# A change to a kernel

A Trainium2 kernel in Tile for eight cores. Each change is traced through the code before it is run; then its result is given, and at the end why.

## The inputs

From the reference program:

~~~python
kernel_name = 'mk_adj_resnorm_d2_adj_r2_5b0937'
~~~

The reference program's inputs, by name, type and shape, before any split over the cores:

~~~text
x: bfloat16 [16, 512, 128]
adj: bfloat16 [512, 512]
L0_gnn_W1: bfloat16 [256, 128]
L0_gnn_b1: bfloat16 [256]
L0_gnn_g1: bfloat16 [256]
L0_gnn_be1: bfloat16 [256]
L0_gnn_W2: bfloat16 [128, 256]
L0_gnn_b2: bfloat16 [128]
L0_gnn_g2: bfloat16 [128]
L0_gnn_be2: bfloat16 [128]
L1_gnn_alpha_train: bfloat16 [512]
L1_gnn_w: bfloat16 [128, 128]
L1_gnn_d: bfloat16 [128]
L1_gnn_fc_in_w: bfloat16 [128, 128]
L1_gnn_fc_in_b: bfloat16 [128]
~~~

## The kernel

This version passes the check below.

~~~python
import concourse.bass as bass
import concourse.tile as tile
from concourse import mybir
from concourse.kernels.custom_comms.operand import DstId, get_peer_info, remote_transfer
from concourse.libnrt import ArmIdentity
from math import comb
BF = mybir.dt.bfloat16
F32 = mybir.dt.float32
ALU = mybir.AluOpType
ACT = mybir.ActivationFunctionType
AX = mybir.AxisListType
EPS = 1e-5
DT = 0.125
SH = 0.125
GROUPS = [list(range(8))]
BY_LOGICAL = {ArmIdentity(k, n=128).logical: ArmIdentity(k, n=128).pa for k in range(128)}
def input_shard_spec():
    return {"x": (("core_a", "core_b", "hbm"), None, None)}
def kernel(tc, ins, outs):
    nc = tc.nc
    out = outs[0]
    V, S, P, T = nc.vector, nc.scalar, nc.gpsimd, nc.tensor
    with tc.sbuf_pool(name="c", bufs=1) as sb, tc.psum_pool(name="pm", bufs=8) as pm:
        def st(shape, dt, name):
            return sb.tile(shape, dt, name=name)
        def bank(nm, dt=F32):
            return pm.tile([128, 512 if dt == F32 else 1024], dt, name=nm, tag="bank")
        wn = st([128, 128], BF, "wn")
        vec = st([8, 128], BF, "vec")
        al = st([128, 4], BF, "al")
        A = st([128, 4, 512], BF, "A")
        X = st([128, 2, 512], BF, "X")
        w1n = st([128, 2, 128], BF, "w1n")
        w2n = st([128, 256], BF, "w2n")
        fcw = st([128, 128], BF, "fcw")
        ident = st([128, 128], BF, "ident")
        ident2 = st([128, 128], BF, "ident2")
        dI = st([128, 128], BF, "dI")
        ones = st([128, 128], BF, "ones")
        mones = st([128, 1], BF, "mones")
        Cb = st([128, 128], BF, "Cb")
        ex1 = st([128, 2, 3], F32, "ex1")
        ex2 = st([128, 3], F32, "ex2")
        ev1 = st([128, 8, 6], F32, "ev1")
        ev2 = st([128, 8, 3], F32, "ev2")
        GX2 = st([128, 8, 4, 64], BF, "GX2")
        GX3 = st([128, 8, 4, 64], BF, "GX3")
        G3 = st([128, 4, 512], BF, "G3")
        GM = st([128, 8, 9, 16], BF, "GM")
        every = [st([128, 8, 512], BF, f"every{b}") for b in range(2)]
        pid = nc.tensor.partition_id()
        pidp = nc.gpsimd.partition_id()
        PQ = st([128, 272], BF, "PQ")
        coefs = sorted({comb(k, j) for k in range(8) for j in range(k + 1)})
        sid = {c: st([128, 128], BF, f"sid{c}") for c in coefs + [9]}
        fcs = {c: st([128, 128], BF, f"fcs{c}") for c in sorted({comb(8, j) for j in range(9)})}
        with tc.collective(replica_groups=GROUPS, shared_outs=[ev1[:], ev2[:], GX2[:], GX3[:], GM[:], every[0][:], every[1][:]], sems=11) as cc, \
                tc.manual_schedule():
            S.preload_act_table_set("abs_reciprocal_sqrt_and_small")
            adj = ins["adj"].rearrange("(p k) m -> p k m", k=4)
            nc.sync.dma_start(A[:, 0:2, :], adj[:, 0:2, :])
            nc.scalar.dma_start(A[:, 2:4, :], adj[:, 2:4, :])
            nc.sync.dma_start(al[:], ins["L1_gnn_alpha_train"].rearrange("(p k) -> p k", k=4))
            nc.sync.dma_start(X[:], ins["x"].rearrange("b (p k) d -> p b (k d)", k=4))
            nc.sync.dma_start(w1n[:], ins["L0_gnn_W1"].rearrange("(c p) d -> p c d", c=2))
            nc.sync.dma_start(wn[:], ins["L1_gnn_w"][:, :])
            nc.sync.dma_start(vec[4:5, :], ins["L1_gnn_d"][:].unsqueeze(0))
            nc.sync.dma_start(vec[0:2, :], ins["L0_gnn_g1"].rearrange("(c p) -> c p", c=2))
            nc.sync.dma_start(vec[2:4, :], ins["L0_gnn_be1"].rearrange("(c p) -> c p", c=2))
            nc.sync.dma_start(vec[5:6, :], ins["L1_gnn_fc_in_b"][:].unsqueeze(0))
            nc.sync.dma_start(vec[6:7, :], ins["L0_gnn_g2"][:].unsqueeze(0))
            nc.sync.dma_start(vec[7:8, :], ins["L0_gnn_be2"][:].unsqueeze(0))
            V.memset(ones[:], 1.0)
            V.memset(mones[:], -1.0)
            mask = st([128, 128, 6], BF, "mask")
            V.memset(mask[:], 1.0)
            V.memset(ex1[:], 1.0)
            V.memset(ex2[:], 1.0)
            eps = st([128, 1], F32, "eps")
            V.memset(eps[:], EPS)
            re = st([128, 4], F32, "re")
            V.memset(re[:], 0.36787944117144233)
            P.affine_select(out=ident[:], in_=ones[:], compare_op=ALU.is_equal, fill=0.0, base=0,
                            pattern=[[-1, 128]], channel_multiplier=1)
            nc.gpsimd.dma_start(fcw[:], ins["L1_gnn_fc_in_w"][:, :])
            nc.gpsimd.dma_start(w2n[:], ins["L0_gnn_W2"][:, :])
            pid16 = pidp * 16
            wide = ones[:].unsqueeze(1).to_broadcast([128, 4, 128])
            def warm(n, nm, half=False):
                wb = bank(nm)
                for _ in range(n):
                    T.matmul(wb[:], lhsT=ones[:], rhs=wide, start=True, stop=True)
                if half:
                    T.matmul(wb[:, 0:256], lhsT=ones[:], rhs=wide[:, 0:2, :], start=True, stop=True)
            warm(5, "w0", True)
            A4 = A[:].rearrange("p k (q j) -> p k j q", j=4)
            rs = st([128, 4], F32, "rs")
            junkA = st([128, 512], BF, "junkA")
            Ad = st([128, 4, 128], BF, "Ad")
            dps = bank("dps")
            ats = [bank(f"at{j}", BF) for j in range(4)]
            V.tensor_scalar(Cb[:], ident[:], 1.0 / 128, None, ALU.subtract)
            V.tensor_scalar(mask[:, :, 3], ident[:], -1.0, 1.0, ALU.mult, ALU.add)
            V.tensor_scalar(dI[:], ident[:], -1.0, None, ALU.mult)
            V.tensor_scalar(ident2[:], ident[:], 2.0, None, ALU.mult)
            sl = list(sid)
            for c in sl[:10]:
                V.tensor_scalar(sid[c][:], Cb[:], DT * c, None, ALU.mult)
            junkV = st([128, 512], BF, "junkV")
            for k in (0, 2):
                P.affine_select(out=Ad[:, k, :], in_=A4[:, k, k, :], compare_op=ALU.is_equal, fill=0.0, base=0,
                                pattern=[[-1, 128]], channel_multiplier=1)
                S.activation(junkA[:], A[:, k, :], ACT.Copy, accum_out=rs[:, k:k + 1])
                V.tensor_tensor_reduce(junkV[:].rearrange("p (q j) -> p q j", j=4), A[:, k + 1, :].rearrange("p (q j) -> p q j", j=4),
                                       mask[:, :, 2 - k:6 - k], 1.0, 0.0, ALU.mult, ALU.add, rs[:, k + 1:k + 2])
            first = [True]
            def colsum(k):
                for j in range(4):
                    T.matmul(dps[:, j:j + 1], lhsT=A4[:, k, j, :], rhs=ones[:, 0:1], start=first[0], stop=False,
                             skip_group_check=True)
                    first[0] = False
            def tposeA(j, k):
                T.transpose(ats[j][:, k * 128:(k + 1) * 128], A4[:, k, j, :], ident[:])
            for k in range(2):
                colsum(k)
            for j, k in ((0, 0), (0, 1), (1, 0), (1, 1), (2, 0)):
                tposeA(j, k)
            for k in range(2, 4):
                colsum(k)
            tposeA(0, 2)
            for j in range(4):
                if j % 2 == 0:
                    T.matmul(dps[:, j:j + 1], lhsT=Ad[:, j, :], rhs=mones[:], start=False, stop=True, skip_group_check=True)
            for j in range(4):
                for k in range((3, 2, 1, 0)[j], 4):
                    tposeA(j, k)
            deg = st([128, 4], F32, "deg")
            dinv = st([128, 4], F32, "dinv")
            V.scalar_tensor_tensor(deg[:], dps[:, 0:4], 1.0, rs[:, 0:4], ALU.add, ALU.add)
            ab = st([128, 4], F32, "ab")
            S.activation(dinv[:], deg[:], ACT.Abs_reciprocal_sqrt)
            AT = st([128, 4, 512], BF, "AT")
            Xs = st([128, 2, 4, 128], BF, "Xs")
            Xv = X[:].rearrange("p b (k d) -> p b k d", k=4)
            dR = st([128, 4, 128], BF, "dR")
            def xs(E, b, k):
                E.tensor_scalar(Xs[:, b, k, :], Xv[:, b, k, :], dinv[:, k:k + 1], None, ALU.mult)
            def unself(k):
                P.tensor_tensor(A4[:, k, k, :], A4[:, k, k, :], ident[:], ALU.subtract)
            P.tensor_tensor(ab[:], re[:], al[:], ALU.pow)
            for k in range(2):
                S.activation(dR[:, k, :], ident[:], ACT.Copy, scale=dinv[:, k:k + 1])
            for j in range(2):
                V.tensor_copy(AT[:, j, :], ats[j][:, 0:512])
                xs(V, 0, j)
            for k in range(2, 4):
                V.tensor_scalar(dR[:, k, :], ident[:], dinv[:, k:k + 1], None, ALU.mult)
            xs(V, 0, 2)
            xs(P, 0, 3)
            V.tensor_copy(AT[:, 2, :], ats[2][:, 0:512])
            S.copy(AT[:, 3, :], ats[3][:, 0:512])
            for k in range(2):
                xs(P, 1, k)
            xs(V, 1, 2)
            V.tensor_scalar(ab[:], ab[:], 1.0, 2.0 / DT, ALU.add, ALU.mult)
            xs(V, 1, 3)
            V.reciprocal(ab[:], ab[:])
            G = st([128, 4, 512], BF, "G")
            G4 = G[:].rearrange("p k (q j) -> p k j q", j=4)
            for k in (0, 2, 1, 3):
                unself(k)
            drow = st([128, 512], F32, "drow")
            aggT = st([128, 2, 512], BF, "aggT")
            wT = st([128, 128], BF, "wT")
            w1T = st([128, 256], BF, "w1T")
            tp = bank("tp", BF)
            T.transpose(tp[:, 256:384], w1n[:, 0, :], ident[:])
            T.transpose(tp[:, 384:512], w1n[:, 1, :], ident[:])
            agg = [bank("agg0")]
            def agg_id(b, js=range(4)):
                for j in js:
                    T.matmul(agg[b][:, j * 128:(j + 1) * 128], lhsT=Xs[:, b, j, :], rhs=ident[:],
                             start=(j == 0), stop=False, skip_group_check=True)
            def agg_mm(b, j, stop=None):
                T.matmul(agg[b][:], lhsT=Xs[:, b, j, :], rhs=AT[:, j, :], start=False, stop=(j == 3) if stop is None else stop, skip_group_check=True)
            drp = bank("drp")
            for j in range(2):
                agg_id(0, (j,))
                agg_mm(0, j)
            T.matmul(drp[:], lhsT=ones[:], rhs=dR[:].rearrange("p k q -> p (k q)"), start=True, stop=True)
            T.transpose(tp[:, 0:128], wn[:], ident[:])
            agg_id(0, range(2, 4))
            agg_mm(0, 3, False)
            agg_mm(0, 2, True)
            S.copy(drow[:], drp[:])
            S.copy(w1T[:], tp[:, 256:512])
            for k in range(2):
                S.activation(G[:, k, :], A[:, k, :], ACT.Copy, scale=ab[:, k:k + 1])
            asum = st([128, 2], F32, "asum")
            ahl = st([128, 2], BF, "ahl")
            def scale_agg(b):
                V.tensor_tensor_reduce(aggT[:, b, :], agg[b][:], drow[:], 1.0, 0.0, ALU.mult, ALU.add, asum[:, b:b + 1])
            fm = st([128, 1], F32, "fm")
            fb = st([128, 1], F32, "fb")
            scale_agg(0)
            V.tensor_scalar(G[:, 2, :], A[:, 2, :], ab[:, 2:3], None, ALU.mult)
            agg.append(bank("agg1"))
            agg_id(1)
            for j in range(4):
                agg_mm(1, j)
            h1 = {}
            bs = st([128, 2, 2, 6], F32, "bs")
            def do_w1(b):
                for c in range(2):
                    h1[c, b] = bank(f"h1{c}{b}")
                    T.matmul(h1[c, b][:], lhsT=w1T[:, c * 128:(c + 1) * 128], rhs=aggT[:, b, :], start=True, stop=True)
            do_w1(0)
            tv = bank("tv", BF)
            T.transpose(tv[:, 0:8], vec[:], ident[0:8, 0:8])
            T.transpose(tv[:, 512:640], w2n[:, 0:128], ident[:])
            T.transpose(tv[:, 640:768], w2n[:, 128:256], ident[:])
            scale_agg(1)
            vc = st([128, 8], F32, "vc")
            ssq = st([128, 2], F32, "ssq")
            junk1 = st([128, 512], BF, "junk1")
            m2 = st([128, 1], F32, "m2")
            S.activation(junk1[:], h1[0, 0][:], ACT.Square, scale=1.0 / 32, accum_out=ssq[:, 0:1])
            S.copy(vc[:], tv[:, 0:8])
            S.copy(wT[:], tp[:, 0:128])
            dc = st([128, 1], F32, "dc")
            wTd = st([128, 128], BF, "wTd")
            do_w1(1)
            V.bn_stats(bs[:, 1, 0, :], h1[1, 0][:])
            P.tensor_copy(PQ[:, 0:16], Cb[:, bass.ds(pid16, 16)])
            P.tensor_tensor(asum[:, 0:1], asum[:, 0:1], asum[:, 1:2], ALU.add)
            P.tensor_copy(ahl[:, 0:1], asum[:, 0:1])
            P.tensor_tensor(ahl[:, 1:2], asum[:, 0:1], ahl[:, 0:1], ALU.subtract)
            P.tensor_scalar(dc[:], vc[:, 4:5], 0.0, 1.0, ALU.max, ALU.min)
            P.tensor_scalar(wTd[:], wT[:], dc[:], None, ALU.mult)
            smp = bank("smp")
            T.matmul(smp[:, 0:1], lhsT=w1T[:, 0:128], rhs=ahl[:, 0:1], start=True, stop=False)
            T.matmul(smp[:, 0:1], lhsT=w1T[:, 0:128], rhs=ahl[:, 1:2], start=False, stop=True)
            S.activation(junk1[:], h1[0, 1][:], ACT.Square, scale=1.0 / 32, accum_out=ssq[:, 1:2])
            S.activation(ex1[:, 0, 1:2], smp[:, 0:1], ACT.Copy, scale=1.0 / 1024)
            S.activation(m2[:], smp[:, 0:1], ACT.Square, scale=1.0 / 1024)
            xtp = bank("xtp", BF)
            for b in range(2):
                for k in range(4):
                    T.transpose(xtp[:, b * 512 + k * 128:b * 512 + (k + 1) * 128], Xv[:, b, k, :], ident[:])
            V.tensor_reduce(fm[:], fcw[:], AX.X, ALU.add)
            V.bn_stats(bs[:, 1, 1, :], h1[1, 1][:])
            V.scalar_tensor_tensor(ex1[:, 0, 2:3], ssq[:, 0:1], ssq[:, 1:2], m2[:], ALU.add, ALU.subtract)
            V.bn_aggr(ex1[:, 1, 1:3], bs[:, 1].rearrange("p b s -> p (b s)"))
            inc1 = cc.remote_dma_broadcast_einops(ev1[:], ex1[:].rearrange("p c s -> p (c s)"),
                                                  remote_sem=cc.sems[0], repeat="R p f -> S p R f")
            cc.wait_inc(cc.sems[0], inc1, acquire=[ev1[:]])
            wp = bank("wp")
            T.matmul(wp[:, 0:128], lhsT=wT[:], rhs=wTd[:], start=True, stop=False)
            T.matmul(wp[:, 0:128], lhsT=ident[:], rhs=dI[:], start=False, stop=True)
            D = st([128, 128], BF, "D")
            V.tensor_scalar(G[:, 3, :], A[:, 3, :], ab[:, 3:4], None, ALU.mult)
            hs = st([128, 2, 2, 512], BF, "hs")
            for c in range(2):
                S.activation(hs[:, c, c, :], h1[c, c][:], ACT.Copy, scale=vc[:, c:c + 1])
            V.tensor_scalar(hs[:, 1, 0, :], h1[1, 0][:], vc[:, 1:2], None, ALU.mult)
            S.activation(D[:], wp[:, 0:128], ACT.Copy, scale=DT)
            xT = st([128, 2, 512], BF, "xT")
            def evac_xT(b):
                S.activation(xT[:, b, :], xtp[:, b * 512:(b + 1) * 512], ACT.Identity, bias=vc[:, 7:8])
            evac_xT(0)
            GT = st([128, 4, 512], BF, "GT")
            gs = st([128, 2, 4, 64], BF, "gs")
            gts = [bank(f"gt{h}", BF) for h in range(2)]
            def tposeG(h):
                for jj in range(2):
                    for k in range(4):
                        o = jj * 512 + k * 128
                        T.transpose(gts[h][:, o:o + 128], G4[:, k, h * 2 + jj, :], ident[:])
            def evac_GT(h):
                S.copy(GT[:, 2 * h:2 * h + 2, :].rearrange("p j n -> p (j n)"), gts[h][:])
            tposeG(0)
            tposeG(1)
            warm(1, "w3")
            D2 = st([128, 128], BF, "D2")
            D4 = PQ[:, 64:192]
            def Pk(k):
                o = 16 * k if k < 4 else 128 + 16 * k
                return PQ[:, o:o + 16]
            P.tensor_scalar(fb[:], vc[:, 5:6], 1.0 / SH, None, ALU.mult)
            P.tensor_tensor(fm[:], fb[:], fm[:], ALU.subtract)
            P.tensor_scalar(fm[:], fm[:], 1.0 / 128, None, ALU.mult)
            for c in fcs:
                P.tensor_scalar(fcs[c][:], fcw[:], fm[:], float(c), ALU.add, ALU.mult)
            for c in sl[10:]:
                P.tensor_scalar(sid[c][:], Cb[:], DT * c, None, ALU.mult)
            def gpow(i):
                gp = bank(f"gp{i}")
                for j in range(4):
                    for k in range(4):
                        rhs = GT[:, k, bass.ds(pid * 64, 64)] if i == 0 else gs[:, 0, k, :]
                        T.matmul(gp[:, j * 64:(j + 1) * 64], lhsT=G4[:, k, j, :], rhs=rhs, start=(k == 0), stop=(k == 3))
                return gp
            p1 = wp
            T.matmul(p1[:, 144:160], lhsT=ident[:], rhs=Pk(0), start=True, stop=False, skip_group_check=True)
            T.matmul(p1[:, 144:160], lhsT=D[:], rhs=Pk(0), start=False, stop=True, skip_group_check=True)
            T.matmul(p1[:, 160:288], lhsT=ident2[:], rhs=D[:], start=False, stop=False, skip_group_check=True)
            T.matmul(p1[:, 160:288], lhsT=D[:], rhs=D[:], start=False, stop=True, skip_group_check=True)
            warm(2, "w4")
            mv1 = st([128, 2, 2], F32, "mv1")
            bv1 = st([128, 2], F32, "bv1")
            rs1 = st([128, 2], F32, "rs1")
            mg1 = st([128, 2], F32, "mg1")
            u1 = st([128, 2], F32, "u1")
            for c in range(2):
                V.bn_aggr(mv1[:, c, :], ev1[:, :, 3 * c:3 * c + 3])
            S.activation(rs1[:], mv1[:, :, 1], ACT.Abs_reciprocal_sqrt, bias=eps[:])
            V.tensor_tensor(mg1[:], mv1[:, :, 0], vc[:, 0:2], ALU.mult)
            V.scalar_tensor_tensor(bv1[:], mv1[:, :, 1], EPS, vc[:, 2:4], ALU.add, ALU.mult)
            for c in range(2):
                V.scalar_tensor_tensor(u1[:, c:c + 1], bv1[:, c:c + 1], rs1[:, c:c + 1], mg1[:, c:c + 1], ALU.mult, ALU.subtract)
            hT = st([128, 2, 2, 512], BF, "hT")
            w2s = st([128, 256], BF, "w2s")
            o2 = {}
            bs2 = st([128, 2, 6], F32, "bs2")
            def relu(c, b):
                if (c, b) == (0, 1):
                    S.activation(hT[:, c, b, :], h1[c, b][:], ACT.Relu, bias=u1[:, c:c + 1], scale=vc[:, c:c + 1])
                else:
                    V.tensor_scalar(hT[:, c, b, :], hs[:, c, b, :], u1[:, c:c + 1], 0.0, ALU.add, ALU.max)
            def do_w2(b):
                o2[b] = bank(f"o2{b}")
                for c in (b, 1 - b):
                    T.matmul(o2[b][:], lhsT=w2s[:, c * 128:(c + 1) * 128], rhs=hT[:, c, b, :], start=(c == b), stop=(c != b))
            for c in range(2):
                S.activation(w2s[:, c * 128:(c + 1) * 128], tv[:, 512 + c * 128:640 + c * 128], ACT.Copy, scale=rs1[:, c:c + 1])
            relu(0, 0)
            relu(1, 0)
            relu(1, 1)
            relu(0, 1)
            V.tensor_copy(GT[:, 3, :], gts[1][:, 512:1024])
            do_w2(0)
            do_w2(1)
            S.copy(Pk(1), p1[:, 144:160])
            S.copy(D2[:], p1[:, 160:288])
            p2 = bank("p2")
            T.matmul(p2[:, 0:32], lhsT=ident[:], rhs=PQ[:, 0:32], start=True, stop=False, skip_group_check=True)
            T.matmul(p2[:, 0:32], lhsT=D2[:], rhs=PQ[:, 0:32], start=False, stop=True, skip_group_check=True)
            T.matmul(p2[:, 32:160], lhsT=ident2[:], rhs=D2[:], start=False, stop=False, skip_group_check=True)
            T.matmul(p2[:, 32:160], lhsT=D2[:], rhs=D2[:], start=False, stop=True, skip_group_check=True)
            evac_GT(0)
            S.copy(GT[:, 2, :], gts[1][:, 0:512])
            S.copy(PQ[:, 32:192], p2[:, 0:160])
            evac_xT(1)
            gp0 = gpow(0)
            p3 = bank("p3")
            T.matmul(p3[:, 0:64], lhsT=ident[:], rhs=PQ[:, 0:64], start=True, stop=False)
            T.matmul(p3[:, 0:64], lhsT=D4, rhs=PQ[:, 0:64], start=False, stop=True)
            S.copy(PQ[:, 192:256], p3[:, 0:64])
            z = {}
            for b in range(2):
                for h in range(2):
                    z[b, h] = bank(f"z{b}{h}")
            def zx(b):
                for k in range(4):
                    T.matmul(z[b, k // 2][:, (k % 2) * 128:(k % 2 + 1) * 128], lhsT=xT[:, b, k * 128:(k + 1) * 128], rhs=Cb[:],
                             start=(k % 2 == 0), stop=False, skip_group_check=True)
            zx(0)
            zx(1)
            mp = bank("mp")
            def do_M(js):
                for j in js:
                    o = mp[:, j * 16:(j + 1) * 16]
                    for q in range(0, 8 - j):
                        cq = comb(q + j, j)
                        if j == 0 and q == 0:
                            cq = 9
                        T.matmul(o, lhsT=sid[cq][:], rhs=Pk(q), start=False, stop=False, skip_group_check=True)
                    T.matmul(o, lhsT=fcs[comb(8, j)][:], rhs=Pk(8 - j), start=(j == 8), stop=True, skip_group_check=True)
            p4 = bank("p4")
            T.matmul(p4[:, 0:16], lhsT=ident[:], rhs=Pk(4), start=True, stop=False)
            T.matmul(p4[:, 0:16], lhsT=D4, rhs=Pk(4), start=False, stop=True)
            do_M(range(8, 2, -1))
            V.bn_stats(bs2[:, 0, :], o2[0][:])
            V.bn_stats(bs2[:, 1, :], o2[1][:])
            V.bn_aggr(ex2[:, 1:3], bs2[:].rearrange("p b s -> p (b s)"))
            inc2 = cc.remote_dma_broadcast_einops(ev2[:], ex2[:], remote_sem=cc.sems[1], repeat="R p f -> S p R f")
            cc.wait_inc(cc.sems[1], inc2, acquire=[ev2[:]])
            os2 = st([128, 2, 512], BF, "os2")
            V.tensor_scalar(os2[:, 0, :], o2[0][:], vc[:, 6:7], None, ALU.mult)
            def Mf(j):
                return GM[:, :, j, :]
            mv2 = st([128, 2], F32, "mv2")
            s2 = st([128, 1], F32, "s2")
            mg2 = st([128, 1], F32, "mg2")
            V.bn_aggr(mv2[:], ev2[:])
            V.tensor_tensor(mg2[:], mv2[:, 0:1], vc[:, 6:7], ALU.mult)
            S.activation(s2[:], mv2[:, 1:2], ACT.Abs_reciprocal_sqrt, bias=eps[:])
            S.activation(os2[:, 1, :], o2[1][:], ACT.Copy, scale=vc[:, 6:7])
            S.copy(gs[:, 0, :, :].rearrange("p j c -> p (j c)"), gp0[:, 0:256])
            incg2 = cc.remote_dma_broadcast_einops(GX2[:].rearrange("p r j c -> p r (j c)"), gs[:, 0].rearrange("p j c -> p (j c)"),
                                                   remote_sem=cc.sems[2], repeat="R p f -> S p R f")
            cc.wait_inc(cc.sems[2], incg2, acquire=[GX2[:]])
            S.copy(Pk(8), p4[:, 0:16])
            oT = st([128, 2, 512], BF, "oT")
            def do_oT(b):
                V.tensor_scalar(oT[:, b, :], os2[:, b, :], mg2[:], None, ALU.subtract)
            do_oT(0)
            Cs = st([128, 128], BF, "Cs")
            V.tensor_scalar(Cs[:], Cb[:], s2[:], None, ALU.mult)
            def do_z(b):
                for k in range(4):
                    T.matmul(z[b, k // 2][:, (k % 2) * 128:(k % 2 + 1) * 128], lhsT=oT[:, b, k * 128:(k + 1) * 128], rhs=Cs[:],
                             start=False, stop=True, skip_group_check=True)
            def ln_stats(zd, za, ss, b6, ja):
                nd, na = len(zd), len(za)
                for g in range(max(nd, na)):
                    if g < nd:
                        V.bn_stats(b6[:, g, :], zd[g])
                    if g < na:
                        S.activation(ja[:], za[g], ACT.Square, scale=128 ** -0.5, accum_out=ss[:, nd + g, 1:2])
            def ln_aggr(nd, ss, b6):
                for g in range(nd):
                    V.bn_aggr(ss[:, g, :], b6[:, g, :])
            def blk(t, i):
                return t[:, i * 128:(i + 1) * 128]
            y = st([128, 2, 4, 128], BF, "y")
            do_z(0)
            gp1 = gpow(1)
            do_M((2, 1, 0))
            ssa = [st([128, 4, 2], F32, f"ssa{b}") for b in range(2)]
            b6a = [st([128, 2, 6], F32, f"b6a{b}") for b in range(2)]
            ja0 = st([128, 128], BF, "ja0")
            def a_stats(b, dve=True, act=True):
                ln_stats([blk(z[b, 0], i) for i in range(2) if dve], [blk(z[b, 1], i) for i in range(2) if act],
                         ssa[b] if dve else ssa[b][:, 2:4, :], b6a[b], ja0)
            def a_norm(b):
                for k in range(2):
                    V.tensor_scalar(y[:, b, k, :], blk(z[b, 0], k), ssa[b][:, k, 1:2], SH, ALU.mult, ALU.add)
                    S.activation(y[:, b, k + 2, :], blk(z[b, 1], k), ACT.Copy, bias=SH, scale=ssa[b][:, k + 2, 1:2])
            a_stats(0)
            ln_aggr(2, ssa[0], b6a[0])
            S.activation(ssa[0][:, :, 1], ssa[0][:, :, 1], ACT.Abs_reciprocal_sqrt, bias=eps[:])
            do_oT(1)
            do_z(1)
            a_norm(0)
            a_stats(1, act=False)
            ln_aggr(2, ssa[1], b6a[1])
            Ms = st([128, 144], BF, "Ms")
            S.copy(Ms[:], mp[:, 0:144])
            incm = cc.remote_dma_broadcast_einops(GM[:].rearrange("p r j e -> p r (j e)"), Ms[:],
                                                  remote_sem=cc.sems[10], repeat="R p f -> S p R f")
            cc.wait_inc(cc.sems[10], incm, acquire=[GM[:]])
            a_stats(1, dve=False)
            S.copy(gs[:, 1, :, :].rearrange("p j c -> p (j c)"), gp1[:, 0:256])
            incg3 = cc.remote_dma_broadcast_einops(GX3[:].rearrange("p r j c -> p r (j c)"), gs[:, 1].rearrange("p j c -> p (j c)"),
                                                   remote_sem=cc.sems[3], repeat="R p f -> S p R f")
            cc.wait_inc(cc.sems[3], incg3, acquire=[GX3[:]])
            S.activation(ssa[1][:, :, 1], ssa[1][:, :, 1], ACT.Abs_reciprocal_sqrt, bias=eps[:])
            a_norm(1)
            U = st([128, 3, 2, 512], BF, "U")
            def do_u(i, b):
                up = bank(f"u{i}{b}")
                for j in (0, 2, 1, 3):
                    rhs = GT[:, j, :] if i == 1 else GX2[:, :, j, :]
                    T.matmul(up[:], lhsT=y[:, b, j, :], rhs=rhs, start=(j == 0), stop=(j == 3))
                if i == 1:
                    V.tensor_copy(U[:, i, b, :], up[:])
                else:
                    S.copy(U[:, i, b, :], up[:])
            def do_yT(b):
                yp = bank(f"yp{b}", BF)
                for k in range(4):
                    T.transpose(yp[:, k * 128:(k + 1) * 128], y[:, b, k, :], ident[:])
                V.tensor_copy(U[:, 0, b, :], yp[:, 0:512])
            Zp = {}
            Zs = {}
            def reg(stage, b, k):
                if (stage, b) == (0, 1):
                    return blk(Zp[stage, b, k], 0)
                return blk(Zp[stage, b, k // 2], k % 2)
            def do_m(stage, b, ks=range(4), ii=range(3)):
                own = (stage, b) == (0, 1)
                for k in ks:
                    if ii[0] == 0 and (own or k % 2 == 0):
                        Zp[stage, b, k if own else k // 2] = bank(f"Z{stage}{b}{k}")
                for i in ii:
                    for k in ks:
                        T.matmul(reg(stage, b, k), lhsT=U[:, i, b, k * 128:(k + 1) * 128], rhs=Mf(3 * stage + i),
                                 start=((own or k % 2 == 0) and i == 0), stop=(stage == 2 and i == 2), skip_group_check=True)
            def do_app(stage, b, ks=range(4)):
                for k in ks:
                    for j in range(4):
                        T.matmul(reg(stage, b, k), lhsT=G3[:, j, k * 128:(k + 1) * 128], rhs=Zs[stage + 1, b][:, j, :], start=False, stop=(j == 3),
                                 skip_group_check=True)
            def evac(stage, b):
                zs = Zs[stage, b] = st([128, 4, 128], BF, f"Zs{stage}{b}")
                V.tensor_copy(zs[:, 0:2, :].rearrange("p k e -> p (k e)"), Zp[stage, b, 0][:, 0:256])
                S.copy(zs[:, 2:4, :].rearrange("p k e -> p (k e)"), Zp[stage, b, 1][:, 0:256])
            o_sb = [st([128, 4, 128], BF, f"o_sb{b}") for b in range(2)]
            ov = out.rearrange("(r b) (p k) d -> p r b (k d)", b=2, k=4)
            def gather(b, pieces):
                flat = o_sb[b][:].rearrange("p k d -> p (k d)")
                parts = [(1, 4), (4, 8)]
                for arm in tc.SwitchCoreId([mybir.EngineType.Pool, mybir.EngineType.SP], n=128):
                    r = arm.logical % 8
                    pa0 = BY_LOGICAL[arm.logical - r]
                    for lo, hi, *sems in pieces:
                        for (q0, q1), sem in zip(parts, sems):
                            if q0 <= r < q1:
                                cc.remote_dma_fused([remote_transfer(
                                    dst_ids=[DstId(rid=pa0.rid, pnc=pa0.pnc)], dma_engine_mask=get_peer_info(arm.pa, pa0).peer_dma_mask,
                                    remote_sem=cc.sems[sem].sem, src=flat[:, lo:hi], dst=every[b][:, r, lo:hi])])
                    if r == 0:
                        for lo, hi, *sems in pieces:
                            for (q0, q1), sem in zip(parts, sems):
                                total = sum(bin(get_peer_info(BY_LOGICAL[arm.logical + q], pa0).peer_dma_mask).count("1") for q in range(q0, q1))
                                cc.wait_inc(cc.sems[sem], total, acquire=[every[b][:, q0:q1, lo:hi]], expected_ns=1500)
                                nc.sync.dma_start(ov[:, q0:q1, b, lo:hi], every[b][:, q0:q1, lo:hi])
            do_u(1, 0)
            do_yT(0)
            do_u(2, 0)
            do_u(1, 1)
            do_m(2, 0)
            evac(2, 0)
            for j in range(4):
                (P if j < 2 else V).tensor_copy(G3[:, j, :].rearrange("p (r c) -> p r c", r=8), GX3[:, :, j, :])
            do_yT(1)
            do_m(1, 0)
            do_app(1, 0)
            evac(1, 0)
            do_m(0, 0)
            do_app(0, 0)
            ss0 = st([128, 4, 2], F32, "ss0")
            b60 = st([128, 2, 6], F32, "b60")
            ln_stats([reg(0, 0, 0), reg(0, 0, 1)], [reg(0, 0, 2), reg(0, 0, 3)], ss0, b60, ja0)
            ln_aggr(2, ss0, b60)
            S.activation(ss0[:, :, 1], ss0[:, :, 1], ACT.Abs_reciprocal_sqrt, bias=eps[:])
            do_u(2, 1)
            for k in range(2):
                V.tensor_scalar(o_sb[0][:, k, :], reg(0, 0, k), ss0[:, k, 1:2], None, ALU.mult)
                S.activation(o_sb[0][:, k + 2, :], reg(0, 0, k + 2), ACT.Copy, scale=ss0[:, k + 2, 1:2])
            nc.sync.dma_start(ov[:, 0, 0, :], o_sb[0][:].rearrange("p k d -> p (k d)"))
            gather(0, [(0, 512, 4, 5)])
            do_m(2, 1, ii=(0, 1))
            do_m(1, 1, ii=(0, 1))
            do_m(2, 1, ii=(2,))
            evac(2, 1)
            do_m(1, 1, ii=(2,))
            do_m(0, 1, ii=(0,))
            do_app(1, 1)
            evac(1, 1)
            do_m(0, 1, ii=(1, 2))
            do_app(0, 1)
            ssf = st([128, 4, 2], F32, "ssf")
            b6f = st([128, 4, 6], F32, "b6f")
            def f_std(h):
                sv = ssf[:, 2 * h:2 * h + 2, 1]
                S.activation(sv, sv, ACT.Abs_reciprocal_sqrt, bias=eps[:])
            def f_norm(k):
                if k % 2 == 0:
                    V.tensor_scalar(o_sb[1][:, k, :], reg(0, 1, k), ssf[:, k, 1:2], None, ALU.mult)
                else:
                    S.activation(o_sb[1][:, k, :], reg(0, 1, k), ACT.Copy, scale=ssf[:, k, 1:2])
            V.bn_stats(b6f[:, 0, :], reg(0, 1, 0))
            S.activation(ja0[:], reg(0, 1, 1), ACT.Square, scale=128 ** -0.5, accum_out=ssf[:, 1, 1:2])
            V.bn_aggr(ssf[:, 0, :], b6f[:, 0, :])
            f_std(0)
            for k in (2, 3):
                V.bn_stats(b6f[:, k, :], reg(0, 1, k))
            f_norm(0)
            f_norm(1)
            for k in (2, 3):
                V.bn_aggr(ssf[:, k, :], b6f[:, k, :])
            f_std(1)
            f_norm(2)
            f_norm(3)
            nc.sync.dma_start(ov[:, 0, 1, :], o_sb[1][:].rearrange("p k d -> p (k d)"))
            gather(1, [(0, 256, 6, 7), (256, 512, 8, 9)])
~~~

## The check

Each version is built for the chip and then run in the instruction-level simulator with its race detector on. The run must end, and the outputs must be finite and agree with the reference within bounds. A version can fail by a data race, a semaphore race, a deadlock, NaN or inf, wrong values, a read of memory that it has not written, or a refusal by the build. The simulator fills memory that was never written with NaN and refuses most reads of bytes that still belong to an earlier tile. Tile gives a tile its slot at its first write; tiles of one tag take their slots in the order in which the code first writes them, while other ready work may be reordered; a deadlock over slots is found when the kernel is built.

## Change 1, to the kernel above

~~~diff
--- before.py
+++ after.py
@@ -265,9 +265,10 @@
             V.tensor_scalar(hs[:, 1, 0, :], h1[1, 0][:], vc[:, 1:2], None, ALU.mult)
             S.activation(D[:], wp[:, 0:128], ACT.Copy, scale=DT)
             xT = st([128, 2, 512], BF, "xT")
-            def evac_xT(b):
-                S.activation(xT[:, b, :], xtp[:, b * 512:(b + 1) * 512], ACT.Identity, bias=vc[:, 7:8])
-            evac_xT(0)
+            xTf = xT[:].rearrange("p b n -> p (b n)")
+            def evac_xT(lo, hi):
+                S.activation(xTf[:, lo:hi], xtp[:, lo:hi], ACT.Identity, bias=vc[:, 7:8])
+            evac_xT(0, 256)
             GT = st([128, 4, 512], BF, "GT")
             gs = st([128, 2, 4, 64], BF, "gs")
             gts = [bank(f"gt{h}", BF) for h in range(2)]
@@ -294,11 +295,12 @@
             for c in sl[10:]:
                 P.tensor_scalar(sid[c][:], Cb[:], DT * c, None, ALU.mult)
             def gpow(i):
-                gp = bank(f"gp{i}")
+                gp = mp[:, 256:512] if i == 0 else bank(f"gp{i}")
                 for j in range(4):
                     for k in range(4):
                         rhs = GT[:, k, bass.ds(pid * 64, 64)] if i == 0 else gs[:, 0, k, :]
-                        T.matmul(gp[:, j * 64:(j + 1) * 64], lhsT=G4[:, k, j, :], rhs=rhs, start=(k == 0), stop=(k == 3))
+                        T.matmul(gp[:, j * 64:(j + 1) * 64], lhsT=G4[:, k, j, :], rhs=rhs, start=(i == 1 and k == 0), stop=(k == 3),
+                                 skip_group_check=(i == 0))
                 return gp
             p1 = wp
             T.matmul(p1[:, 144:160], lhsT=ident[:], rhs=Pk(0), start=True, stop=False, skip_group_check=True)
@@ -348,14 +350,30 @@
             T.matmul(p2[:, 32:160], lhsT=ident2[:], rhs=D2[:], start=False, stop=False, skip_group_check=True)
             T.matmul(p2[:, 32:160], lhsT=D2[:], rhs=D2[:], start=False, stop=True, skip_group_check=True)
             evac_GT(0)
+            S.copy(PQ[:, 32:192], p2[:, 0:160])
             S.copy(GT[:, 2, :], gts[1][:, 0:512])
-            S.copy(PQ[:, 32:192], p2[:, 0:160])
-            evac_xT(1)
+            evac_xT(256, 1024)
+            p3 = p2[:, 160:224]
+            T.matmul(p3, lhsT=ident[:], rhs=PQ[:, 0:64], start=False, stop=False, skip_group_check=True)
+            T.matmul(p3, lhsT=D4, rhs=PQ[:, 0:64], start=False, stop=True, skip_group_check=True)
+            V.bn_stats(bs2[:, 0, :], o2[0][:])
+            V.bn_stats(bs2[:, 1, :], o2[1][:])
+            V.bn_aggr(ex2[:, 1:3], bs2[:].rearrange("p b s -> p (b s)"))
+            inc2 = cc.remote_dma_broadcast_einops(ev2[:], ex2[:], remote_sem=cc.sems[1], repeat="R p f -> S p R f")
+            cc.wait_inc(cc.sems[1], inc2, acquire=[ev2[:]])
+            V.tensor_copy(PQ[:, 192:256], p3)
+            mp = bank("mp")
+            def do_M(js):
+                for j in js:
+                    o = mp[:, j * 16:(j + 1) * 16]
+                    for q in range(0, 8 - j):
+                        cq = comb(q + j, j)
+                        if j == 0 and q == 0:
+                            cq = 9
+                        T.matmul(o, lhsT=sid[cq][:], rhs=Pk(q), start=False, stop=False, skip_group_check=True)
+                    T.matmul(o, lhsT=fcs[comb(8, j)][:], rhs=Pk(8 - j), start=(j == 8), stop=True, skip_group_check=True)
+            do_M(range(8, 2, -1))
             gp0 = gpow(0)
-            p3 = bank("p3")
-            T.matmul(p3[:, 0:64], lhsT=ident[:], rhs=PQ[:, 0:64], start=True, stop=False)
-            T.matmul(p3[:, 0:64], lhsT=D4, rhs=PQ[:, 0:64], start=False, stop=True)
-            S.copy(PQ[:, 192:256], p3[:, 0:64])
             z = {}
             for b in range(2):
                 for h in range(2):
@@ -366,25 +384,9 @@
                              start=(k % 2 == 0), stop=False, skip_group_check=True)
             zx(0)
             zx(1)
-            mp = bank("mp")
-            def do_M(js):
-                for j in js:
-                    o = mp[:, j * 16:(j + 1) * 16]
-                    for q in range(0, 8 - j):
-                        cq = comb(q + j, j)
-                        if j == 0 and q == 0:
-                            cq = 9
-                        T.matmul(o, lhsT=sid[cq][:], rhs=Pk(q), start=False, stop=False, skip_group_check=True)
-                    T.matmul(o, lhsT=fcs[comb(8, j)][:], rhs=Pk(8 - j), start=(j == 8), stop=True, skip_group_check=True)
-            p4 = bank("p4")
-            T.matmul(p4[:, 0:16], lhsT=ident[:], rhs=Pk(4), start=True, stop=False)
-            T.matmul(p4[:, 0:16], lhsT=D4, rhs=Pk(4), start=False, stop=True)
-            do_M(range(8, 2, -1))
-            V.bn_stats(bs2[:, 0, :], o2[0][:])
-            V.bn_stats(bs2[:, 1, :], o2[1][:])
-            V.bn_aggr(ex2[:, 1:3], bs2[:].rearrange("p b s -> p (b s)"))
-            inc2 = cc.remote_dma_broadcast_einops(ev2[:], ex2[:], remote_sem=cc.sems[1], repeat="R p f -> S p R f")
-            cc.wait_inc(cc.sems[1], inc2, acquire=[ev2[:]])
+            p4 = p2[:, 224:240]
+            T.matmul(p4, lhsT=ident[:], rhs=Pk(4), start=False, stop=False, skip_group_check=True)
+            T.matmul(p4, lhsT=D4, rhs=Pk(4), start=False, stop=True, skip_group_check=True)
             os2 = st([128, 2, 512], BF, "os2")
             V.tensor_scalar(os2[:, 0, :], o2[0][:], vc[:, 6:7], None, ALU.mult)
             def Mf(j):
@@ -400,7 +402,7 @@
             incg2 = cc.remote_dma_broadcast_einops(GX2[:].rearrange("p r j c -> p r (j c)"), gs[:, 0].rearrange("p j c -> p (j c)"),
                                                    remote_sem=cc.sems[2], repeat="R p f -> S p R f")
             cc.wait_inc(cc.sems[2], incg2, acquire=[GX2[:]])
-            S.copy(Pk(8), p4[:, 0:16])
+            S.copy(Pk(8), p4)
             oT = st([128, 2, 512], BF, "oT")
             def do_oT(b):
                 V.tensor_scalar(oT[:, b, :], os2[:, b, :], mg2[:], None, ALU.subtract)
~~~

### Trace

1. Hunks in order.
 - `evac_xT(b)` becomes `evac_xT(lo, hi)` over `xTf`, a flat view of `xT`. The first call moves columns 0:256 of `xtp`.
 - `gpow(0)` writes `mp[:, 256:512]` instead of its own bank, with `start` always False and the group check skipped. `gpow(1)` keeps its bank.
 - On ScalarE, the `PQ[:, 32:192]` copy moves ahead of the `GT[:, 2, :]` copy, and `evac_xT(256, 1024)` follows.
 - `p3` becomes `p2[:, 160:224]`, its evacuation moves to VectorE, and the bn_stats/`inc2` block moves up before it.
 - `mp`, `do_M` and `do_M(range(8, 2, -1))` move ahead of `gpow(0)` and `zx`.
 - `p4` becomes `p2[:, 224:240]` and is issued after `zx`. Tag "bank" loses three tiles: gp0, p3 and p4.

2. Does `evac_xT` still cover `xT`? `xtp` is [128, 1024] bf16, and `xT` has 2*512 = 1024 columns per partition, contiguous, so `xTf` column n matches `xtp` column n. The calls give 0:256 and 256:1024. The bias `vc[:, 7:8]` is per partition and does not depend on the split. Nothing reads `xT` until `zx(0)`, which comes after both calls. No old-style call `evac_xT(1)` remains.

3. Is `mp` bound when `gpow(0)` runs? `gpow` is defined earlier and names `mp` as a variable of the enclosing function. `mp = bank("mp")` runs before `gp0 = gpow(0)`, so it is bound at the call. `gp0` is then a 256-column access pattern, and the later `gp0[:, 0:256]` covers all of it.

4. With `start=False` throughout, does `gpow(0)` add onto stale data? The first `do_M` trip is j=8: `range(0, 0)` is empty, so the one matmul is `fcs[1]` with `Pk(0)`, `start=True`, on `mp[:, 128:144]`. The Trainium skill's PSUM page says such a matmul clears the written bits of the whole 2 KiB bank on the quadrants written. The output has 128 partitions, so all of 0:512 is cleared.
 `gpow(0)` j=0: k=0 at 256:320 finds clear bits and overwrites; k=1, 2, 3 add. j=3 does the same at 448:512. M uses columns 0:144, so the ranges are disjoint.

5. Does anything clear the bits between? `do_M` j=7 to 3 all have `start=False`, and so does the later `do_M((2, 1, 0))`. Its j=2 columns 32:48 are untouched since the clear, so q=0 overwrites and the rest add. j=1 and j=0 go alike. `gpow(1)` does use `start=True`, but in a different bank, where each j region finishes before the next start.

6. `p3` and `p4` in `p2`. The only start in that bank is `p2[:, 0:32]` with `ident`. It clears 0:512; columns 160:224 and 224:240 remain clear until their `ident` matmul, which overwrites, and the `D4` matmul adds. The sums equal those of the former separate banks. The ranges 0:160, 160:224 and 224:240 do not overlap.

7. Can two engines hit the `p2` bank together? ScalarE reads `p2[:, 0:160]` into `PQ[:, 32:192]`. The `p3` matmuls read `PQ[:, 0:64]` and `D4` = `PQ[:, 64:192]`, so they need that copy complete. VectorE then reads `p3` into `PQ[:, 192:256]`. The `p4` matmuls read `Pk(4)`, offset 128+64 = 192, so they need the VectorE copy. `S.copy(Pk(8), p4)` reads `p4` after that. Each handover in the bank carries a data dependency.

8. The same for `mp`. ScalarE reads `gp0` into `gs[:, 0]`. TensorE's next write to `mp` is `do_M((2, 1, 0))`, behind `gpow(1)`, whose `rhs` is `gs[:, 0, k, :]`. The skill states that MATMULs start and complete in program order, so the late M writes follow that read. `Ms` copies `mp[:, 0:144]` after the last M matmul.

9. Does the early `do_M` read powers not yet written? j=3 uses q=0..4 and `Pk(5)`. `Pk(0..3)` lies in 0:64, while `Pk(4)` and `Pk(5)` lie in 192:224, written by `V.tensor_copy(PQ[:, 192:256], p3)` above it. j=8 to 4 need less. `Pk(8)` (256:272) is needed only by j=0, in `do_M((2, 1, 0))`, after its ScalarE copy. Reading fp32 PSUM into bf16 SBUF is legal for VectorE.

10. GT order. `gpow(0)` reads GT 0..3: `evac_GT(0)` fills 0 and 1, the ScalarE copy 2, the VectorE copy 3. All precede it. Both halves of `gts[1]` share a bank, read by VectorE and ScalarE; same-bank pairs within a tile are serialized by Tile, and their relative order is unchanged.

11. Bank slots, 8 in all. At the first write of `p2`, the tiles that must still be held are `xtp`, gt0, gt1, o20, o21 and `p2`: six. Before `mp`, `xtp` and both gt tiles have readers whose inputs precede it. `mp` and four z tiles then give o20, o21, `p2`, `mp`, z*4 = 8 exactly.
 Next is `gp1`. o20 is released by the VectorE `os2[:, 0, :]` write, o21 by the ScalarE one, and `p2` by `S.copy(Pk(8), p4)`. None depends on a TensorE instruction at or after `gp1`: `p4`, `do_w2` and the vector copies are all earlier. No cycle appears. The earlier arrangement had o20, o21, gp0, four z and `mp` held when p4 asked for a slot, so pressure falls.

12. The moved exchange. `ex2[:, 1:3]` comes from bn_aggr over both `bs2` halves, and o20, o21 are written earlier by `do_w2`. `inc2` still uses `cc.sems[1]`, once, with `acquire=[ev2[:]]`, and `V.bn_aggr(mv2[:], ev2[:])` comes after. If VectorE stood behind that wait, peers' sends need only their own `o2`, not `p3`, so no cross-core cycle forms. Order against `inc1` and `incg2` is kept.

13. Weighing. The riskiest new access is `gpow(0)` accumulating into `mp` without any start. It is closed by `start=(j == 8)` on the matmul that `do_M(range(8, 2, -1))` issues first, and by `gs[:, 0]` ordering the later writes. The `p2` sharing closes through `PQ`. No fault was found; the forecast is that the version passes.

Verdict before the run: it passes the check (chance of passing: 90 in 100).

### Result

The version passed the check.

## Why change 1 passed

A near version deadlocked:

~~~text
concourse.bass_interp.DeadlockException: Deadlock detected!
Tile z11_506 (needed by I-513, InstMatmult from kernel.py::376) is waiting for a slot of tag 'bank' of pool 'pm' (bufs=8); all of that tag's slots are held by gp0_486, mp_464, o20_444, o21_447, p3_461, z00_503, z01_504, z10_505.
If the tiles on a line above must be live at the same time, raise bufs= for their tag or give some of them another tag.
Core 0, ins I-514, InstMatmult from kernel.py::376 deadlocked waiting for instruction I-513, InstMatmult from kernel.py::376 to start in instruction I-514
[cut]
~~~

From that version to this one (the hunks that bear on the fault; one other is left out):

~~~diff
--- before.py
+++ after.py
@@ -296,9 +296,10 @@
                 P.tensor_scalar(sid[c][:], Cb[:], DT * c, None, ALU.mult)
             def gpow(i):
-                gp = bank(f"gp{i}")
+                gp = mp[:, 256:512] if i == 0 else bank(f"gp{i}")
                 for j in range(4):
                     for k in range(4):
                         rhs = GT[:, k, bass.ds(pid * 64, 64)] if i == 0 else gs[:, 0, k, :]
-                        T.matmul(gp[:, j * 64:(j + 1) * 64], lhsT=G4[:, k, j, :], rhs=rhs, start=(k == 0), stop=(k == 3))
+                        T.matmul(gp[:, j * 64:(j + 1) * 64], lhsT=G4[:, k, j, :], rhs=rhs, start=(i == 1 and k == 0), stop=(k == 3),
+                                 skip_group_check=(i == 0))
                 return gp
             p1 = wp
@@ -353,7 +354,13 @@
             S.copy(GT[:, 2, :], gts[1][:, 0:512])
             evac_xT(256, 1024)
-            p3 = bank("p3")
-            T.matmul(p3[:, 0:64], lhsT=ident[:], rhs=PQ[:, 0:64], start=True, stop=False)
-            T.matmul(p3[:, 0:64], lhsT=D4, rhs=PQ[:, 0:64], start=False, stop=True)
+            p3 = p2[:, 160:224]
+            T.matmul(p3, lhsT=ident[:], rhs=PQ[:, 0:64], start=False, stop=False, skip_group_check=True)
+            T.matmul(p3, lhsT=D4, rhs=PQ[:, 0:64], start=False, stop=True, skip_group_check=True)
+            V.bn_stats(bs2[:, 0, :], o2[0][:])
+            V.bn_stats(bs2[:, 1, :], o2[1][:])
+            V.bn_aggr(ex2[:, 1:3], bs2[:].rearrange("p b s -> p (b s)"))
+            inc2 = cc.remote_dma_broadcast_einops(ev2[:], ex2[:], remote_sem=cc.sems[1], repeat="R p f -> S p R f")
+            cc.wait_inc(cc.sems[1], inc2, acquire=[ev2[:]])
+            V.tensor_copy(PQ[:, 192:256], p3)
             mp = bank("mp")
             def do_M(js):
@@ -378,13 +385,7 @@
             zx(0)
             zx(1)
-            p4 = bank("p4")
-            T.matmul(p4[:, 0:16], lhsT=ident[:], rhs=Pk(4), start=True, stop=False)
-            T.matmul(p4[:, 0:16], lhsT=D4, rhs=Pk(4), start=False, stop=True)
-            V.bn_stats(bs2[:, 0, :], o2[0][:])
-            V.bn_stats(bs2[:, 1, :], o2[1][:])
-            V.bn_aggr(ex2[:, 1:3], bs2[:].rearrange("p b s -> p (b s)"))
-            inc2 = cc.remote_dma_broadcast_einops(ev2[:], ex2[:], remote_sem=cc.sems[1], repeat="R p f -> S p R f")
-            cc.wait_inc(cc.sems[1], inc2, acquire=[ev2[:]])
-            V.tensor_copy(PQ[:, 192:256], p3[:, 0:64])
+            p4 = p2[:, 224:240]
+            T.matmul(p4, lhsT=ident[:], rhs=Pk(4), start=False, stop=False, skip_group_check=True)
+            T.matmul(p4, lhsT=D4, rhs=Pk(4), start=False, stop=True, skip_group_check=True)
             os2 = st([128, 2, 512], BF, "os2")
             V.tensor_scalar(os2[:, 0, :], o2[0][:], vc[:, 6:7], None, ALU.mult)
~~~

The weakest place is the bank budget around `zx`: o20, o21, `p2`, `mp` and four z tiles make exactly eight. What keeps it right, along with the shared banks, is `V.tensor_copy(PQ[:, 192:256], p3)`, coded before `do_M` and before the `p4` matmuls. Every read of `Pk(4)` and `Pk(5)` then follows the write, and VectorE reaches `os2[:, 0, :]`, which releases o20, without waiting on later TensorE work.

The near version had that copy after `p4`'s matmuls. Both read `Pk(4)`, columns 192:208, so the copy, the first write to those columns, had to wait for them. `p4` stood behind I-513 on TensorE: the third matmul of `zx(1)`, the first write of z11. z11 lacked a slot because all eight were held, p3 by the blocked copy.

Likely, as the message names holders only, the rest followed. o20 waited on `os2[:, 0, :]` behind the copy on VectorE. ScalarE waited on `mv2` for `s2`, ahead of its readers of o21 and gp0. `mp` waited for `Ms`.

The rule, from the message and tile tracking, is that a slot returns only after its tile's last access, which for the tiles named here is the last reader. Moving gp0, p3 and p4 into existing banks also lowers the demand: seven tiles (o20, o21, `p2`, `mp` and three z) are held when z11 asks, so z11 gets the eighth slot wherever the copy stands. The two repairs came together, and the run does not separate them. The kernel before the change evacuated p3 with `S.copy` before `p4`.

On a chip. No chip run of this version is shown, and a pass in the simulator leaves that open.

The trace in hindsight. Steps 9 and 11 decided it: step 9 puts the copy above `do_M`, and step 11 counts eight and finds each release free of later TensorE work. Step 11 is false in "six" at `p2`'s first write: `wp` is left out, whose `S.copy(D2[:], p1[:, 160:288])` comes after the `Pk(1)` copy that write needs, so it can be seven. That is still within eight and changes nothing. Its last sentence is false too: before the change `mp` took its slot at its first write, in `do_M(range(8, 2, -1))`, which is coded after the `p4` matmuls, so `mp` was not held when `p4` asked. `mp` asked last, with o20, o21, gp0, four z tiles and p4 making eight ahead of it, so the pressure falls all the same. The pass settles in the simulator the `start=False` sums of steps 4 to 6. No step rested on left-out lines.

To carry over. When a PSUM evacuation is moved later, list the matmuls coded before it that read its destination, and check whether any stands behind a tile that needs the slot the evacuation would free.
